# A change to a kernel

A Trainium2 kernel in raw Bass. Each change is traced through the code before it is run; then its result is given, and at the end why.

## The inputs

From the reference program:

~~~python
kernel_name = 'mk_gnn_preln_d2_gnn_r8_a943b3'
~~~

The reference program's inputs, by name, type and shape:

~~~text
x: float32 [1250, 512]
src: int32 [20000]
dst: int32 [20000]
edge_attr_64: float32 [20000, 64]
L0_gnn_W1: float32 [1088, 512]
L0_gnn_b1: float32 [512]
L0_gnn_W2: float32 [512, 512]
L0_gnn_b2: float32 [512]
L0_gnn_W3: float32 [1024, 512]
L0_gnn_b3: float32 [512]
L0_gnn_W4: float32 [512, 512]
L0_gnn_b4: float32 [512]
L0_gnn_gamma: float32 [512]
L0_gnn_beta: float32 [512]
L1_gnn_W_self: float32 [512, 512]
L1_gnn_W_neigh: float32 [512, 512]
L1_gnn_bias: float32 [512]
L1_gnn_gamma: float32 [512]
L1_gnn_beta: float32 [512]
~~~

## The kernel

This version passes the check below. Parts that the changes do not touch are left out, as marked.

~~~python
from contextlib import ExitStack
import numpy as np
import concourse.bass as bass
from concourse import mybir
F32 = mybir.dt.float32
F32R = mybir.dt.float32r
I32 = mybir.dt.int32
BF16 = mybir.dt.bfloat16
ALU = mybir.AluOpType
ACT = mybir.ActivationFunctionType
AX = mybir.AxisListType
P = 128
D = 512
C = D // P
DE = 64
N_NODES = 1250
N_EDGES = 20000
NT = -(-N_NODES // P)
NP = NT * P
NG = NT // 2
ET = -(-N_EDGES // P)
ET += ET % 2
EP = ET * P
PAIRS = ET // 2
QUADS = -(-ET // 4)
LAST_QUAD = ET - 4 * (QUADS - 1)
GW = 2 * P
LAST_BASE = NP - P
EPS = 1e-5
EXP_CAP = float(2.0 ** 30)
Z_CAP = 20.0
LN2 = float(np.log(2.0))
SET_NAME = "natural_log_exp_and_others"
W_ORDER = ["W1a", "W1b", "W3a", "W2", "W3b", "W4", "Ws", "Wn"]
W_SLOT = {"W1a": 0, "W1b": 1, "W3a": 2, "W2": 3, "W3b": 0, "W4": 1, "Ws": 2, "Wn": 3}
def build(nc, x, src_t, dst_t, dst_r, ea_t, ident_d, iota_d, w, v, out):
    assert NT % 2 == 0 and PAIRS % 2 == 1 and PAIRS >= 7 and QUADS % 2 == 0
    def scratch(name, shape, dt=F32):
        return nc.dram_tensor(name, shape, dt, kind="Internal").ap()
    tab_a = scratch("tab_a", [NP, D])
    tab_b = scratch("tab_b", [NP, D])
    tab_h = scratch("tab_h", [NP, D])
    tab_h2 = scratch("tab_h2", [NP, D])
    base_d = scratch("base_d", [1, QUADS], I32)
    span_d = scratch("span_d", [1, QUADS], I32)
    ctx = ExitStack()
    with ctx:
        top = [-(-nc.sbuf_base // 64) * 64]
        def sb(name, shape, dt=F32):
            size = int(np.prod(shape[1:])) * (2 if dt == BF16 else 4)
            t = nc.alloc_sbuf_tensor_at(name, shape, dt, offset=top[0])
            top[0] += -(-size // 64) * 64
            assert top[0] <= nc.sbuf_usable_end, (name, top[0])
            return t
        def sem(name):
            return ctx.enter_context(nc.semaphore(name))
# ... lines 57 to 69 left out
        iota = sb("iota", [P, P])
        windows = sb("windows", [P, NT])
        src_i = sb("src_i", [P, 4 * QUADS], I32)
        dst_i = sb("dst_i", [P, 4 * QUADS], I32)
        dst_f = sb("dst_f", [P, 4 * QUADS])
        dst_rel = sb("dst_rel", [P, 4 * QUADS])
        base_b = sb("base_b", [P, QUADS], I32)
        span_row = sb("span_row", [1, QUADS], I32)
        span_max = sb("span_max", [1, 1], I32)
        phase = top[0]
        w1c_raw = sb("w1c_raw", [P, D])
        b2raw = sb("b2raw", [P, D])
        b1b = sb("b1b", [P, D])
        xin = [sb(f"xin{j}", [P, D]) for j in range(2)]
        hout = [sb(f"hout{j}", [P, D]) for j in range(2)]
        hT_hi = sb("hT_hi", [P, C, GW], F32R)
        hT_lo = sb("hT_lo", [P, C, GW], F32R)
        a_sb = [sb(f"a_sb{j}", [P, D]) for j in range(2)]
        b_sb = [sb(f"b_sb{j}", [P, D]) for j in range(2)]
        dr = sb("dr", [QUADS, 4 * P], I32)
        dr_min = sb("dr_min", [QUADS, 1])
        dr_max = sb("dr_max", [QUADS, 1])
        dr_base = sb("dr_base", [QUADS, 1], I32)
        dr_span = sb("dr_span", [QUADS, 1], I32)
        bn0 = sb("bn0", [P, 2, 6])
        mv0 = sb("mv0", [P, 2, 2])
        rs0 = sb("rs0", [P, 2, 4])
        top[0] = phase
        ga = [sb(f"ga{q}", [P, 2, D]) for q in range(2)]
        gb = [sb(f"gb{q}", [P, 2, D]) for q in range(2)]
        idx_ab = [sb(f"idx_ab{q}", [P, 4], I32) for q in range(2)]
        r1 = sb("r1", [P, 2, D])
        r2 = [sb(f"r2{q}", [P, 2, D]) for q in range(2)]
        h1f = sb("h1f", [P, 2, D])
        h1_hi = [sb(f"h1_hi{q}", [P, C, GW], F32R) for q in range(2)]
        h1_lo = [sb(f"h1_lo{q}", [P, C, GW], F32R) for q in range(2)]
        ea_raw = [sb(f"ea_raw{q}", [P, GW]) for q in range(2)]
        ea_st = [sb(f"ea_st{q}", [P, GW], F32R) for q in range(2)]
        onehot = [sb(f"onehot{j}", [P, P]) for j in range(4)]
        end1 = top[0]
        top[0] = phase
        x1 = sb("x1", [P, NT, D])
        g_hi = sb("g_hi", [P, C, GW], F32R)
        g_lo = sb("g_lo", [P, C, GW], F32R)
        z3 = sb("z3", [P, 2, D])
        r3 = sb("r3", [P, 2, D])
        u_hi = sb("u_hi", [P, C, GW], F32R)
        u_lo = sb("u_lo", [P, C, GW], F32R)
        xt = [sb(f"xt{j}", [P, D]) for j in range(2)]
        ht = [sb(f"ht{j}", [P, D]) for j in range(2)]
        h2o = [sb(f"h2o{j}", [P, D]) for j in range(2)]
        bn2 = sb("bn2", [P, 2, 6])
        mv2 = sb("mv2", [P, 2, 2])
        rs2 = sb("rs2", [P, 2, 4])
        gr = [z3[:, 0, :], z3[:, 1, :], r3[:, 0, :], r3[:, 1, :]]
        idx_r = [sb(f"idx_r{h}", [P, 4], I32) for h in range(2)]
        one3 = [sb(f"one3{j}", [P, P]) for j in range(4)]
        count3 = [sb(f"count3{j}", [P, P], BF16) for j in range(4)]
        psum = ctx.enter_context(nc.psum_tensor("psum", [P, 8, D], F32))
        s_const = sem("const_in")
        s_wraw = [sem(f"w_raw_in{i}") for i in range(2)]
        s_xin = [sem(f"x_in{j}") for j in range(2)]
        s_tabh = [sem(f"h_stored{j}") for j in range(2)]
        s_taba = [sem(f"a_stored{j}") for j in range(2)]
        s_tabb = [sem(f"b_stored{j}") for j in range(2)]
        s_based = sem("base_stored")
        s_basein = sem("base_in")
        s_ga = [[sem(f"a_rows{q}{j}") for j in range(2)] for q in range(2)]
        s_gb = [[sem(f"b_rows{q}{j}") for j in range(2)] for q in range(2)]
        s_ea = [sem(f"edge_attr_in{q}") for q in range(2)]
        s_ht2 = [sem(f"node_rows_in{j}") for j in range(2)]
        s_h2st = [sem(f"h2_stored{j}") for j in range(2)]
        s_gr = [sem(f"h2_rows{j}") for j in range(4)]
        s_out = [sem(f"out_stored{j}") for j in range(2)]
        s_b2clear = sem("b2_rows_cleared")
        s_ones = sem("ones_set")
        s_ones_r = sem("ones_r_set")
        s_apart = sem("apart")
        s_b2 = sem("b2_steps")
        s_whi = sem("w_hi_ready")
        s_wlo = sem("w_lo_ready")
        s_ix = sem("index_steps")
        s_bn = sem("ln0_stats")
        s_mv = sem("ln0_moments")
        s_ln = sem("ln0_log")
        s_rstd = sem("ln0_rstd")
        s_nmr = sem("ln0_shift")
        s_h = sem("h_ready")
        s_hTp = sem("hT_in_psum")
        s_hThi = sem("hT_hi_ready")
        s_hT = sem("hT_ready")
        s_aps = sem("a_in_psum")
        s_bps = sem("b_in_psum")
        s_aev = sem("a_copied")
        s_bev = sem("b_copied")
        s_pps = sem("p_in_psum")
        s_pev = sem("p_copied")
        s_idx = sem("gather_index")
        s_eahi = sem("edge_attr_hi")
        s_east = sem("edge_attr_split")
        s_ab = sem("a_plus_b")
        s_pre1 = sem("z1_in_psum")
        s_e1, s_c1, s_q1, s_l1, s_x1 = (sem(f"mish1_{k}") for k in ("exp", "cap", "square", "log", "quotient"))
        s_h1 = sem("h1_chunks")
        s_h1hi = sem("h1_hi_ready")
        s_h1s = sem("h1_split")
        s_pre2 = sem("z2_in_psum")
        s_e2, s_c2, s_q2, s_l2, s_x2 = (sem(f"mish2_{k}") for k in ("exp", "cap", "square", "log", "quotient"))
        s_msg = sem("messages")
        s_hot = sem("onehot_ready")
        s_seg = sem("segment_in_psum")
        s_agg = sem("segment_added")
        s_edge_done = sem("agg_complete")
        s_pe_edge = sem("pe_edges_done")
        s_ghi = sem("agg_hi")
        s_gs = sem("agg_split")
        s_z3p = sem("z3_in_psum")
        s_z3 = sem("z3_ready")
# ... lines 188 to 209 left out
        s_hot3 = sem("onehot3_ready")
        s_seg3 = sem("segment3_in_psum")
        s_agg3 = sem("segment3_added")
        s_n3 = sem("neighbours_complete")
# ... lines 214 to 230 left out
        def since(eng, s, value):
            if not isinstance(value, int) or value > 0:
                eng.wait_ge(s, value)
        def over_groups(eng, body):
            body(0)
            with eng.Fori(1, NG) as g:
                body(g)
        def apart(eng):
            eng.sem_inc(s_apart, 1)
        def three_pass(pe, o, a_hi, a_lo, b_hi, b_lo, first, last):
            pe.matmul(o, a_hi, b_hi, start=first, stop=False)
            pe.matmul(o, a_hi, b_lo, start=False, stop=False)
            return pe.matmul(o, a_lo, b_hi, start=False, stop=last)
        @block.sync
        def _(sp):
            def load_w(k):
                if k >= 2:
                    sp.wait_ge(s_wlo, k - 1)
                sp.dma_start(w_raw[k % 2][:], w[W_ORDER[k]].rearrange("(c p) n -> p c n", p=P)
                             ).then_inc(s_wraw[k % 2], 16)
# ... lines 251 to 258 left out
            sp.dma_start(iota[:], iota_d[:, 0:P].partition_broadcast(P)).then_inc(s_const, 16)
            sp.dma_start(windows[:], iota_d[:, P:].partition_broadcast(P)).then_inc(s_const, 16)
            sp.dma_start(b1b[:], v["b1"].partition_broadcast(P)).then_inc(s_const, 16)
            for k in vec:
# ... lines 263 to 273 left out
            def stores(g, last):
                for j in range(2):
                    n = 2 * g + j
                    sp.wait_ge(s_h, n + 1)
                    sp.dma_start(tab_h[bass.ds(n * P, P), :], hout[j][:]).then_inc(s_tabh[j], 16)
                    if not last:
                        sp.dma_start(xin[j][:], x[bass.ds((n + 2) * P, P), :]).then_inc(s_xin[j], 16)
                for j in range(2):
# ... lines 282 to 291 left out
            sp.dma_start(span_row[:], span_d).then_inc(s_basein, 16)
            with sp.Fori(0, NG - 1) as g:
                stores(g, False)
            stores(NG - 1, True)
            def load_ea(m, c):
                p = 2 * m + c
                for half in range(2):
                    sp.dma_start(ea_raw[c % 2][half * DE:(half + 1) * DE, :],
                                 ea_t[:, bass.ds(p * GW, GW)]).then_inc(s_ea[c % 2], 16)
# ... lines 301 to 307 left out
            for k in (4, 5, 6):
                load_w(k)
            with sp.Fori(1, (PAIRS - 1) // 2) as m:
                for c in range(2):
                    sp.wait_ge(s_east, 2 * m + c - 1)
# ... lines 313 to 318 left out
            def rows_in(g):
                for j in range(2):
                    n = 2 * g + j
                    sp.dma_start(xt[j][:], x[bass.ds(n * P, P), :]).then_inc(s_ht2[j], 16)
                    sp.dma_start(ht[j][:], tab_h[bass.ds(n * P, P), :]).then_inc(s_ht2[j], 16)
            def h2_out(g):
                for j in range(2):
                    n = 2 * g + j
                    sp.wait_ge(s_h2, n + 1)
                    sp.dma_start(tab_h2[bass.ds(n * P, P), :], h2o[j][:]).then_inc(s_h2st[j], 16)
            rows_in(0)
            with sp.Fori(0, NG - 1) as g:
                h2_out(g)
                sp.wait_ge(s_x1r, 2 * g + 2)
                rows_in(g + 1)
            h2_out(NG - 1)
            with sp.Fori(0, NG) as g:
                for j in range(2):
                    n = 2 * g + j
# ... lines 338 to 343 left out
        def _(pool):
# ... lines 345 to 347 left out
            def split_w(k):
                slot = W_SLOT[W_ORDER[k]]
                pool.wait_ge(s_whi, k + 1)
                pool.tensor_tensor(w_lo[slot][:], w_raw[k % 2][:], w_hi[slot][:].bitcast(F32),
                                   ALU.subtract).then_inc(s_wlo, 1)
            for k in range(4):
                split_w(k)
            def gather(m, c):
# ... lines 356 to 359 left out
                pool.wait_ge(s_idx, 2 * p + 2)
                apart(pool)
                for j in range(2):
                    pool.indirect_dma_start(
                        out=ga[q][:, j, :], out_offset=None, in_=tab_a,
                        in_offset=bass.IndirectOffsetOnAxis(ap=idx_ab[q][:, j:j + 1], axis=0)
                    ).then_inc(s_ga[q][j], 16)
                    pool.indirect_dma_start(
                        out=gb[q][:, j, :], out_offset=None, in_=tab_b,
                        in_offset=bass.IndirectOffsetOnAxis(ap=idx_ab[q][:, 2 + j:3 + j], axis=0)
                    ).then_inc(s_gb[q][j], 16)
            for j in range(2):
                pool.wait_ge(s_tabh[j], 16 * NG)
                pool.wait_ge(s_taba[j], 16 * NG)
                pool.wait_ge(s_tabb[j], 16 * NG)
            pool.wait_ge(s_pev, NG)
            gather(0, 0)
            gather(0, 1)
            for k in (4, 5, 6):
                split_w(k)
            def h1_low(m, c):
                p = 2 * m + c
                pool.wait_ge(s_h1hi, p + 1)
                pool.tensor_tensor(h1_lo[c % 2][:], h1f[:].rearrange("p a b -> p (a b)").rearrange(
                    "p (c e) -> p c e", c=C), h1_hi[c % 2][:].bitcast(F32), ALU.subtract).then_inc(s_h1s, 1)
            def step(m, c, more=True):
                p = 2 * m + c
                if more:
                    pool.wait_ge(s_pre1, p + 1)
                    gather(m, c + 2)
                h1_low(m, c)
            with pool.Fori(0, (PAIRS - 3) // 2) as m:
                step(m, 0)
                step(m, 1)
            step((PAIRS - 3) // 2, 0)
            step((PAIRS - 3) // 2, 1, False)
            step((PAIRS - 1) // 2, 0, False)
            split_w(7)
            with pool.Fori(0, NG) as g:
                for j in range(2):
                    n = 2 * g + j
                    pool.wait_ge(s_ht2[j], 32 * g + 32)
                    pool.tensor_tensor(ht[j][:], ht[j][:], vec["b4"][:], ALU.add).then_inc(s_hb, 1)
                    pool.tensor_tensor(xt[j][:], xt[j][:], vec["beta0"][:], ALU.add).then_inc(s_xb, 1)
            for j in range(2):
                pool.wait_ge(s_h2st[j], 16 * NG)
            def gather3(quad, h, count=4, first=False):
                t = 4 * quad
                if not first:
                    pool.wait_ge(s_seg3, t - 3)
                pool.tensor_copy(idx_r[h][:, 0:count], src_i[:, bass.ds(t, count)]).then_inc(s_idx3, 1)
                for j in range(count):
                    if j == 0:
                        pool.wait_ge(s_idx3, quad + 1)
                    elif not first:
                        pool.wait_ge(s_seg3, t + j - 3)
                    apart(pool)
                    pool.indirect_dma_start(
                        out=gr[j], out_offset=None, in_=tab_h2,
                        in_offset=bass.IndirectOffsetOnAxis(ap=idx_r[h][:, j:j + 1], axis=0)).then_inc(s_gr[j], 16)
            gather3(0, 0, first=True)
            gather3(1, 1)
            with pool.Fori(1, ET // 8) as k:
                for h in range(2):
                    gather3(2 * k + h, h)
            for quad in range(ET // 8 * 2, -(-ET // 4)):
                gather3(quad, quad % 2, min(4, ET - 4 * quad))
            with pool.Fori(0, NT) as n:
                pool.tensor_tensor(x1[:, bass.ds(n, 1), :].rearrange("p a d -> p (a d)"),
                                   x1[:, bass.ds(n, 1), :].rearrange("p a d -> p (a d)"),
                                   vec["beta1"][:], ALU.add).then_inc(s_xb4, 1)
        @block.scalar
        def _(act):
            act.preload_act_table_set(SET_NAME)
            def nodes0(g):
                for j in range(2):
                    n = 2 * g + j
                    act.wait_ge(s_mv, n + 1)
                    act.activation(rs0[:, j, 0:1], mv0[:, j, 1:2], ACT.Ln, bias=EPS).then_inc(s_ln, 1)
                    act.wait_ge(s_ln, n + 1)
                    act.activation(rs0[:, j, 1:2], rs0[:, j, 0:1], ACT.Exp, scale=-0.5).then_inc(s_rstd, 1)
                    act.wait_ge(s_nmr, n + 1)
                    since(act, s_tabh[j], 16 * g)
                    act.activation(hout[j][:], xin[j][:], ACT.Relu, bias=rs0[:, j, 2:3],
                                   scale=rs0[:, j, 1:2]).then_inc(s_h, 1)
                for j in range(2):
                    n = 2 * g + j
                    act.wait_ge(s_aps, n + 1)
                    since(act, s_taba[j], 16 * g)
                    act.activation(a_sb[j][:], psum[:, 2 + j, :], ACT.Copy).then_inc(s_aev, 1)
                act.wait_ge(s_pps, g + 1)
                for c in range(C):
                    ins = act.activation(keep[:, bass.ds(g, 1), c * GW:(c + 1) * GW].rearrange("p a d -> p (a d)"),
                                         psum[:, 6 + c // 2, (c % 2) * GW:(c % 2 + 1) * GW],
                                         ACT.Identity, bias=b3col[:, c:c + 1])
                ins.then_inc(s_pev, 1)
            over_groups(act, nodes0)
            def e1(m, c):
                act.wait_ge(s_pre1, 2 * m + c + 1)
                act.activation(r1[:], psum[:, 0:2, :], ACT.Exp).then_inc(s_e1, 1)
            def sq1(m, c):
                act.wait_ge(s_c1, 2 * m + c + 1)
                act.activation(r1[:], r1[:], ACT.Square, bias=1.0).then_inc(s_q1, 1)
            def ln1(m, c):
                act.wait_ge(s_q1, 2 * m + c + 1)
                act.activation(r1[:], r1[:], ACT.Ln, bias=1.0).then_inc(s_l1, 1)
            def x1q(m, c):
                act.wait_ge(s_l1, 2 * m + c + 1)
                act.activation(r1[:], r1[:], ACT.Exp, bias=LN2, scale=-1.0).then_inc(s_x1, 1)
            def e2(m, c):
                act.wait_ge(s_pre2, 2 * (2 * m + c) + 2)
                q = c % 2
                act.activation(r2[q][:], psum[:, 2 + 2 * q:4 + 2 * q, :], ACT.Exp, scale=-1.0).then_inc(s_e2, 1)
            def sq2(m, c):
                act.wait_ge(s_c2, 2 * m + c + 1)
                act.activation(r2[c % 2][:], r2[c % 2][:], ACT.Square, bias=1.0).then_inc(s_q2, 1)
            def ln2(m, c):
                act.wait_ge(s_q2, 2 * m + c + 1)
                act.activation(r2[c % 2][:], r2[c % 2][:], ACT.Ln, bias=1.0).then_inc(s_l2, 1)
            def x2q(m, c):
                act.wait_ge(s_l2, 2 * m + c + 1)
                act.activation(r2[c % 2][:], r2[c % 2][:], ACT.Exp, bias=LN2, scale=-1.0).then_inc(s_x2, 1)
            def step(m, c):
                e1(m, c + 1)
                sq2(m, c - 1)
                sq1(m, c + 1)
                ln2(m, c - 1)
                ln1(m, c + 1)
                x1q(m, c + 1)
                x2q(m, c - 1)
                e2(m, c)
# ... lines 491 to 495 left out
            e2(0, 0)
            with act.Fori(0, (PAIRS - 3) // 2) as m:
                step(m, 1)
                step(m, 2)
# ... lines 500 to 507 left out
            def rstd(n, j, s_m, s_l, s_r, k):
                act.wait_ge(s_m, k)
                act.activation(rs2[:, j, 0:1], mv2[:, j, 1:2], ACT.Ln, bias=EPS).then_inc(s_l, 1)
                act.wait_ge(s_l, k)
                act.activation(rs2[:, j, 1:2], rs2[:, j, 0:1], ACT.Exp, scale=-0.5).then_inc(s_r, 1)
            def nodes2(g):
                act.wait_ge(s_c3, g + 1)
                act.activation(r3[:], r3[:], ACT.Exp).then_inc(s_e3, 1)
                act.wait_ge(s_e3, g + 1)
                act.activation(r3[:], r3[:], ACT.Square, bias=1.0).then_inc(s_q3, 1)
                act.wait_ge(s_q3, g + 1)
                act.activation(r3[:], r3[:], ACT.Ln, bias=1.0).then_inc(s_l3, 1)
                act.wait_ge(s_l3, g + 1)
                act.activation(r3[:], r3[:], ACT.Exp, bias=LN2, scale=-1.0).then_inc(s_x3, 1)
                for j in range(2):
                    n = 2 * g + j
# ... lines 524 to 529 left out
            over_groups(act, nodes2)
            with act.Fori(0, NG) as g:
                for j in range(2):
                    rstd(None, j, s_mv4, s_ln4, s_rstd4, 2 * g + j + 1)
        @block.vector
        def _(dve):
            dve.memset(ones_r[:].bitcast(F32), 1.0).then_inc(s_ones_r, 1)
            def split_w(k):
                slot = W_SLOT[W_ORDER[k]]
                dve.wait_ge(s_wraw[k % 2], 16 * (k // 2 + 1))
                dve.tensor_copy(w_hi[slot][:], w_raw[k % 2][:]).then_inc(s_whi, 1)
            N_CONST = 16 * (1 + 3 + 2 + 1 + len(vec) + C + 2 + 2)
            def ln0(g, j):
                n = 2 * g + j
                dve.wait_ge(s_xin[j], 16 * g + 16)
                apart(dve)
                dve.bn_stats(bn0[:, j, :], xin[j][:]).then_inc(s_bn, 1)
                dve.wait_ge(s_bn, n + 1)
                apart(dve)
                dve.bn_aggr(mv0[:, j, :], bn0[:, j, :]).then_inc(s_mv, 1)
                dve.wait_ge(s_rstd, n + 1)
                dve.wait_ge(s_mv, n + 1)
                dve.tensor_scalar(rs0[:, j, 2:3], mv0[:, j, 0:1], -1.0, rs0[:, j, 1:2],
                                  ALU.mult, ALU.mult).then_inc(s_nmr, 1)
# ... lines 554 to 575 left out
            dve.wait_ge(s_ix, 2)
            dve.tensor_scalar(dr_min[:], dr_min[:], float(LAST_BASE), None, ALU.min).then_inc(s_ix, 1)
            dve.wait_ge(s_ix, 3)
            dve.tensor_copy(dr_base[:], dr_min[:]).then_inc(s_ix, 1)
            dve.tensor_tensor(dr_span[:], dr_max[:], dr_min[:], ALU.subtract).then_inc(s_ix, 1)
            dve.tensor_copy(w1c_hi[:], w1c_raw[:]).then_inc(s_b2, 1)
            dve.tensor_scalar(b2rows[:], b2raw[:], -1.0, None, ALU.mult).then_inc(s_b2, 1)
            dve.wait_ge(s_b2, 2)
            dve.tensor_tensor(w1c_lo[:], w1c_raw[:], w1c_hi[:].bitcast(F32), ALU.subtract).then_inc(s_b2, 1)
# ... lines 585 to 598 left out
            def ea_split(m, c):
                q = c % 2
                p = 2 * m + c
                dve.wait_ge(s_ea[q], 32 * (m + c // 2) + 32)
                dve.tensor_copy(ea_st[q][:], ea_raw[q][:]).then_inc(s_eahi, 1)
                dve.wait_ge(s_eahi, p + 1)
                dve.tensor_tensor(ea_st[q][DE:P, :], ea_raw[q][DE:P, :], ea_st[q][DE:P, :].bitcast(F32),
                                  ALU.subtract).then_inc(s_east, 1)
            def ab_sum(m, c):
                q = c % 2
                for j in range(2):
                    dve.wait_ge(s_ga[q][j], 16 * (m + c // 2) + 16)
                    dve.wait_ge(s_gb[q][j], 16 * (m + c // 2) + 16)
                dve.tensor_tensor(ga[q][:], ga[q][:], gb[q][:], ALU.add).then_inc(s_ab, 1)
            def cap1(m, c):
                dve.wait_ge(s_e1, 2 * m + c + 1)
                dve.tensor_scalar(r1[:], r1[:], EXP_CAP, None, ALU.min).then_inc(s_c1, 1)
            def cap2(m, c):
                dve.wait_ge(s_e2, 2 * m + c + 1)
                dve.tensor_scalar(r2[c % 2][:], r2[c % 2][:], EXP_CAP, None, ALU.min).then_inc(s_c2, 1)
            def tail1(m, c):
                p = 2 * m + c
                dve.wait_ge(s_x1, p + 1)
                since(dve, s_h1s, p)
                for b in range(2):
                    dve.scalar_tensor_tensor(h1f[:, b, :], r1[:, b, :], 1.0, psum[:, b, :],
                                             ALU.subtract, ALU.mult).then_inc(s_h1, 1)
            def h1_high(m, c, first=False):
                p = 2 * m + c
                dve.wait_ge(s_h1, 2 * p + 2)
                if not first:
                    dve.wait_ge(s_pre2, 2 * p - 2)
                dve.tensor_copy(h1_hi[c % 2][:].rearrange("p c e -> p (c e)"),
                                h1f[:].rearrange("p a b -> p (a b)")).then_inc(s_h1hi, 1)
            def tail2(m, c):
                q = c % 2
                dve.wait_ge(s_x2, 2 * m + c + 1)
                for j in range(2):
                    dve.scalar_tensor_tensor(r2[q][:, j, :], r2[q][:, j, :], 1.0, psum[:, 2 + 2 * q + j, :],
                                             ALU.subtract, ALU.mult).then_inc(s_msg, 1)
            def edges(sorted_tiles):
                def hots(m, c):
                    p = 2 * m + c
                    for j in range(2):
                        dve.tensor_scalar(onehot[2 * (c % 2) + j][:], iota[:, 0:P],
                                          dst_rel[:, bass.ds(2 * p + j, 1)], None, ALU.is_equal).then_inc(s_hot, 1)
                def add(m, c):
                    p = 2 * m + c
                    base = dve.value_load(base_b[0:1, bass.ds(m + c // 2, 1)], min_val=0, max_val=LAST_BASE)
                    dve.wait_ge(s_seg, p + 1)
                    dve.wait_ge(s_agg, p)
                    dst = aggT[:, 0:C, bass.ds(base, P)]
                    dve.tensor_tensor(dst, dst, psum[:, 6 + c % 2, :].rearrange("p (c e) -> p c e", c=C),
                                      ALU.add).then_inc(s_agg, 1)
                def every_window(m, c):
                    p = 2 * m + c
                    for j in range(2):
                        t = 2 * p + j
                        with dve.Fori(0, NT // 2) as k:
                            for b in range(2):
                                nth = t * NT + 2 * k + b
                                dve.wait_ge(s_agg, nth + 1)
                                dve.tensor_scalar(onehot[b][:], iota[:], windows[:, bass.ds(2 * k + b, 1)],
                                                  dst_f[:, bass.ds(t, 1)], ALU.add, ALU.is_equal).then_inc(s_hot, 1)
                                dve.wait_ge(s_seg, nth + 1)
# ... lines 664 to 666 left out
                add_up = add if sorted_tiles else every_window
                def step(m, c, begun=2, last=False, ea=True, ab=True):
                    if not last:
                        cap1(m, c + 1)
                    if begun >= 2:
# ... lines 672 to 676 left out
                    if ab:
                        ab_sum(m, c + 2)
                    if not last:
                        tail1(m, c + 1)
                        h1_high(m, c + 1, begun == 0)
                    if begun >= 1:
                        tail2(m, c - 1)
                    cap2(m, c)
                if not sorted_tiles:
                    dve.sem_inc(s_agg, 1)
                cap1(0, 0)
# ... lines 688 to 703 left out
                add_up(mm, 4)
                dve.wait_ge(s_agg, PAIRS if sorted_tiles else ET * NT + 1)
            ea_split(0, 0)
            ea_split(0, 1)
# ... lines 708 to 719 left out
            split_w(7)
            dve.memset(z3[:, 0, 0:1], 0.0).then_inc(s_edge_done, 1)
            dve.wait_ge(s_edge_done, 1)
            def group2(g):
                since(dve, s_z3p, g)
                src = aggT[:, 0:C, bass.ds(g * GW, GW)]
                dve.tensor_copy(g_hi[:], src).then_inc(s_ghi, 1)
                dve.wait_ge(s_ghi, g + 1)
                dve.tensor_tensor(g_lo[:], src, g_hi[:].bitcast(F32), ALU.subtract).then_inc(s_gs, 1)
                dve.wait_ge(s_z3p, g + 1)
                dve.tensor_tensor(z3[:].rearrange("p a b -> p (a b)"),
                                  keep[:, bass.ds(g, 1), :].rearrange("p a d -> p (a d)"),
                                  psum[:, 0:2, :].rearrange("p a b -> p (a b)"), ALU.add).then_inc(s_z3, 1)
                dve.wait_ge(s_z3, g + 1)
                dve.tensor_scalar(r3[:], z3[:], Z_CAP, None, ALU.min).then_inc(s_c3, 1)
                dve.wait_ge(s_x3, g + 1)
                dve.scalar_tensor_tensor(r3[:], r3[:], 1.0, z3[:], ALU.subtract, ALU.mult).then_inc(s_u, 1)
                dve.wait_ge(s_u, g + 1)
                dve.tensor_copy(u_hi[:].rearrange("p c e -> p (c e)"),
                                r3[:].rearrange("p a b -> p (a b)")).then_inc(s_uhi, 1)
                dve.wait_ge(s_uhi, g + 1)
                dve.tensor_tensor(u_lo[:].rearrange("p c e -> p (c e)"), r3[:].rearrange("p a b -> p (a b)"),
# ... lines 742 to 774 left out
                for j in range(2):
# ... lines 776 to 778 left out
                    dve.wait_ge(s_h2T, n + 1)
                    dve.tensor_copy(u_hi[:, :, part], pt).then_inc(s_h2hi, 1)
                    dve.wait_ge(s_h2hi, n + 1)
                    dve.tensor_tensor(u_lo[:, :, part], pt, u_hi[:, :, part].bitcast(F32),
# ... lines 783 to 791 left out
            def seg3(b):
                return psum[:, 2 * b:2 * b + 2, :].rearrange("p a b -> p (a b)")[:, 0:(C + 1) * P].rearrange(
                    "p (c e) -> p c e", c=C + 1)
            def hot(t, j):
                for one in (one3, count3):
                    ins = dve.tensor_scalar(one[j][:], iota[:], dst_rel[:, bass.ds(t, 1)], None, ALU.is_equal)
                ins.then_inc(s_hot3, 1)
            def neighbours(sorted_tiles):
                if sorted_tiles:
                    def add(quad, b, count=4, more=4):
                        for j in range(4):
                            if j < more:
                                dve.wait_ge(s_seg3, 4 * quad + j + 1)
                                hot(4 * quad + j + 4, j)
                            if j == 0:
                                base = dve.value_load(base_b[0:1, bass.ds(quad, 1)], min_val=0, max_val=LAST_BASE)
                        dve.wait_ge(s_seg3, 4 * quad + count)
                        dve.wait_ge(s_agg3, quad)
                        dst = aggT[:, :, bass.ds(base, P)]
                        dve.tensor_tensor(dst, dst, seg3(b), ALU.add).then_inc(s_agg3, 1)
                    for j in range(4):
                        hot(j, j)
                    for b in range(2):
                        add(b, b)
                    with dve.Fori(1, (QUADS - 2) // 2) as k:
                        for b in range(2):
                            add(2 * k + b, b)
                    add(QUADS - 2, 0, more=LAST_QUAD)
                    add(QUADS - 1, 1, count=LAST_QUAD, more=0)
                    dve.wait_ge(s_agg3, QUADS)
                else:
                    dve.sem_inc(s_agg3, 1)
                    with dve.Fori(0, ET) as t:
                        with dve.Fori(0, NT // 2) as k:
                            for b in range(2):
                                nth = t * NT + 2 * k + b
                                dve.wait_ge(s_agg3, nth + 1)
                                for one in (one3, count3):
                                    ins = dve.tensor_scalar(one[b][:], iota[:], windows[:, bass.ds(2 * k + b, 1)],
                                                            dst_f[:, bass.ds(t, 1)], ALU.add, ALU.is_equal)
                                ins.then_inc(s_hot3, 1)
                                dve.wait_ge(s_deg, nth + 1)
                                dst = aggT[:, :, bass.ds((2 * k + b) * P, P)]
                                dve.tensor_tensor(dst, dst, seg3(b), ALU.add).then_inc(s_agg3, 1)
                    dve.wait_ge(s_agg3, ET * NT + 1)
            with dve.If(widest < P):
                neighbours(True)
            with dve.Else():
                neighbours(False)
            deg = aggT[:, C, :]
            dve.wait_ge(s_n3, 1)
            dve.tensor_scalar(deg, deg, 1.0, None, ALU.max).then_inc(s_mean, 1)
            dve.wait_ge(s_mean, 1)
            dve.reciprocal(deg, deg).then_inc(s_mean, 1)
# ... lines 846 to 849 left out
            def nodes4(g):
                part = aggT[:, 0:C, bass.ds(g * GW, GW)]
                since(dve, s_nps, 2 * g)
                dve.tensor_copy(g_hi[:], part).then_inc(s_mhi, 1)
                dve.wait_ge(s_mhi, g + 1)
                dve.tensor_tensor(g_lo[:], part, g_hi[:].bitcast(F32), ALU.subtract).then_inc(s_ms, 1)
                for j in range(2):
                    n = 2 * g + j
# ... lines 858 to 862 left out
                    dve.wait_ge(s_h4, n + 1)
                    apart(dve)
                    dve.bn_stats(bn2[:, j, :], ht[j][:]).then_inc(s_bn4, 1)
                    dve.wait_ge(s_bn4, n + 1)
                    apart(dve)
                    dve.bn_aggr(mv2[:, j, :], bn2[:, j, :]).then_inc(s_mv4, 1)
                    dve.wait_ge(s_mv4, n + 1)
# ... lines 870 to 880 left out
        def _(pe):
            def square(o, lhs_hi, lhs_lo, name, e0, first=True, last=True):
                slot = W_SLOT[name]
                for c in range(C):
                    cols = slice(e0, e0 + P)
                    mm = three_pass(pe, o, lhs_hi[:, c, cols], lhs_lo[:, c, cols], w_hi[slot][:, c, :],
                                    w_lo[slot][:, c, :], first and c == 0, last and c == C - 1)
                return mm
            def turned(bank, name, rhs_hi, rhs_lo):
                slot = W_SLOT[name]
                for f in range(C):
                    o = psum[:, bank + f // 2, (f % 2) * GW:(f % 2 + 1) * GW]
                    for c in range(C):
                        cols = slice(f * P, (f + 1) * P)
                        mm = three_pass(pe, o, w_hi[slot][:, c, cols], w_lo[slot][:, c, cols], rhs_hi[:, c, :],
                                        rhs_lo[:, c, :], c == 0, c == C - 1)
                return mm
# ... lines 898 to 922 left out
            pe.wait_ge(s_ones_r, 1)
            def z1(m, c, first=False):
                p = 2 * m + c
                q = c % 2
                pe.wait_ge(s_east, p + 1)
                pe.wait_ge(s_ab, p + 1)
                for f in range(C):
                    if not first and f % 2 == 0:
                        pe.wait_ge(s_h1, 2 * p - 1 + f // 2)
                    cols = slice(f * P, (f + 1) * P)
                    at = (f % 2) * GW
                    o = psum[:, f // 2, at:at + GW]
                    pe.matmul(o, w1c_hi[:, cols], ea_st[q][:], start=True, stop=False)
                    pe.matmul(o, w1c_lo[:, cols], ea_st[q][:], start=False, stop=False)
                    for j in range(2):
                        oj = psum[:, f // 2, at + j * P:at + (j + 1) * P]
                        mm = pe.matmul(oj, ga[q][:, j, cols], ident[:], is_transpose=True, start=False, stop=j == 1)
                mm.then_inc(s_pre1, 1)
            def z2(m, c, early=False):
                p = 2 * m + c
                q = c % 2
                slot = W_SLOT["W2"]
                pe.wait_ge(s_h1hi, p + 1)
                if not early:
                    pe.wait_ge(s_msg, 2 * p - 2)
                for j in range(2):
                    o = psum[:, 2 + 2 * q + j, :]
                    pe.matmul(o, ones_r[:], b2rows[:], start=True, stop=False)
                    for k in range(C):
                        for part in (w_hi, w_lo):
                            pe.matmul(o, h1_hi[q][:, k, j * P:(j + 1) * P], part[slot][:, k, :],
                                      start=False, stop=False)
                pe.wait_ge(s_h1s, p + 1)
                for j in range(2):
                    for k in range(C):
                        mm = pe.matmul(psum[:, 2 + 2 * q + j, :], h1_lo[q][:, k, j * P:(j + 1) * P],
                                       w_hi[slot][:, k, :], start=False, stop=k == C - 1)
                    mm.then_inc(s_pre2, 1)
            def edges(sorted_tiles):
                def sums(m, c, first=False):
                    p = 2 * m + c
                    q = c % 2
                    pe.wait_ge(s_msg, 2 * p + 2)
                    pe.wait_ge(s_hot, 2 * p + 2)
                    if not first:
                        pe.wait_ge(s_agg, p - 1)
                    for f in range(C):
                        for j in range(2):
                            mm = pe.matmul(psum[:, 6 + q, f * P:(f + 1) * P], r2[q][:, j, f * P:(f + 1) * P],
                                           onehot[2 * q + j][:], start=j == 0, stop=j == 1)
                    mm.then_inc(s_seg, 1)
                def every_window(m, c, first=False):
                    p = 2 * m + c
                    q = c % 2
                    for j in range(2):
                        t = 2 * p + j
                        pe.wait_ge(s_msg, t + 1)
                        apart(pe)
                        with pe.Fori(0, NT // 2) as k:
                            for b in range(2):
                                pe.wait_ge(s_hot, t * NT + 2 * k + b + 1)
                                for f in range(C):
                                    mm = pe.matmul(psum[:, 6 + b, f * P:(f + 1) * P],
                                                   r2[q][:, j, f * P:(f + 1) * P], onehot[b][:],
                                                   start=True, stop=True)
                                mm.then_inc(s_seg, 1)
                add_up = sums if sorted_tiles else every_window
                def step(m, c, more=True):
                    add_up(m, c - 2)
                    z2(m, c)
                    if more:
                        z1(m, c + 2)
                z1(0, 1)
                z2(0, 0, early=True)
                z1(0, 2)
                z2(0, 1, early=True)
                z1(0, 3)
                add_up(0, 0, first=True)
                z2(0, 2)
                z1(0, 4)
                mm = (PAIRS - 3) // 2
                with pe.Fori(1, mm) as m:
                    step(m, 1)
                    step(m, 2)
                step(mm, 1, more=False)
                step(mm, 2, more=False)
                add_up(mm, 1)
                add_up(mm, 2)
            z1(0, 0, first=True)
            pe.wait_ge(s_ix, 6)
            widest = pe.value_load(span_max[:], min_val=0, max_val=NP)
            with pe.If(widest < P):
                edges(True)
            with pe.Else():
                edges(False)
            pe.sem_inc(s_pe_edge, 1)
            pe.wait_ge(s_wlo, 5)
            def nodes2(g):
                pe.wait_ge(s_gs, g + 1)
                since(pe, s_z3, g)
                turned(0, "W3b", g_hi, g_lo).then_inc(s_z3p, 1)
                pe.wait_ge(s_us, g + 1)
                pe.wait_ge(s_wlo, 6)
                for j in range(2):
                    since(pe, s_y, 2 * g)
                    square(psum[:, 2 + j, :], u_hi, u_lo, "W4", j * P).then_inc(s_o4, 1)
                for j in range(2):
                    pe.wait_ge(s_h2, 2 * g + j + 1)
                    since(pe, s_h2s, 2 * g)
                    for c in range(C):
                        tr = pe.transpose(psum[:, 4 + j, c * P:(c + 1) * P], h2o[j][:, c * P:(c + 1) * P], ident[:])
                    tr.then_inc(s_h2T, 1)
                pe.wait_ge(s_wlo, 7)
                for j in range(2):
                    pe.wait_ge(s_h2s, 2 * g + j + 1)
                    since(pe, s_q, 2 * g)
                    square(psum[:, 6 + j, :], u_hi, u_lo, "Ws", j * P).then_inc(s_qps, 1)
            over_groups(pe, nodes2)
            def sum3(j, hot, b, first=True, last=True):
                for f in range(C):
                    pe.matmul(psum[:, 2 * b, f * P:(f + 1) * P], gr[j][:, f * P:(f + 1) * P], one3[hot][:],
                              start=first and f == 0, stop=last and f == C - 1)
                return pe.matmul(psum[:, 2 * b + 1, 0:P], ones_b[:], count3[hot][:], start=first, stop=last)
            pe.wait_ge(s_q, NT)
            def quad3(quad, b, count=4, early=False):
                if not early:
                    pe.wait_ge(s_agg3, quad - 1)
                for j in range(count):
                    pe.wait_ge(s_gr[j], 16 * (quad + 1))
                    pe.wait_ge(s_hot3, 4 * quad + j + 1)
                    sum3(j, j, b, j == 0, j == count - 1).then_inc(s_seg3, 1)
            def neighbours(sorted_tiles):
                if sorted_tiles:
                    for b in range(2):
                        quad3(b, b, early=True)
                    with pe.Fori(1, (QUADS - 2) // 2) as k:
                        for b in range(2):
                            quad3(2 * k + b, b)
                    quad3(QUADS - 2, 0)
                    quad3(QUADS - 1, 1, LAST_QUAD)
                else:
                    def windows(t, j, use):
                        pe.wait_ge(s_gr[j], 16 * use)
                        apart(pe)
                        with pe.Fori(0, NT // 2) as k:
                            for b in range(2):
                                pe.wait_ge(s_hot3, t * NT + 2 * k + b + 1)
                                sum3(j, b, b).then_inc(s_deg, 1)
                        pe.wait_ge(s_deg, t * NT + NT)
                        pe.sem_inc(s_seg3, 1)
                    with pe.Fori(0, ET // 4) as k:
                        for j in range(4):
                            windows(4 * k + j, j, k + 1)
                    for j in range(ET % 4):
                        windows(ET // 4 * 4 + j, j, ET // 4 + 1)
            with pe.If(widest < P):
                neighbours(True)
            with pe.Else():
                neighbours(False)
            pe.sem_inc(s_n3, 1)
            pe.wait_ge(s_wlo, 8)
            def nodes4(g):
                pe.wait_ge(s_ms, g + 1)
                for j in range(2):
                    since(pe, s_h4, 2 * g)
                    square(psum[:, 4 + j, :], g_hi, g_lo, "Wn", j * P).then_inc(s_nps, 1)
            over_groups(pe, nodes4)
def kernel(x, src, dst, edge_attr_64, L0_gnn_W1, L0_gnn_b1, L0_gnn_W2, L0_gnn_b2, L0_gnn_W3, L0_gnn_b3,
           L0_gnn_W4, L0_gnn_b4, L0_gnn_gamma, L0_gnn_beta, L1_gnn_W_self, L1_gnn_W_neigh, L1_gnn_bias,
           L1_gnn_gamma, L1_gnn_beta):
    import concourse.bacc as bacc
    from concourse.bass_utils import run_bass_kernel_spmd
    W1, W3 = np.asarray(L0_gnn_W1), np.asarray(L0_gnn_W3)
    row = lambda a: np.ascontiguousarray(np.asarray(a).reshape(1, -1))
    pad_edges = QUADS * 4 * P - N_EDGES
    src_p = np.concatenate([np.asarray(src), np.zeros(pad_edges, np.int32)])
    dst_p = np.concatenate([np.asarray(dst), np.full(pad_edges, N_NODES, np.int32)])
    ea = np.concatenate([np.asarray(edge_attr_64), np.zeros((EP - N_EDGES, DE), np.float32)])
    arrays = {
        "x": np.concatenate([np.asarray(x), np.zeros((NP - N_NODES, D), np.float32)]),
        "src_t": np.ascontiguousarray(src_p.reshape(4 * QUADS, P).T),
        "dst_t": np.ascontiguousarray(dst_p.reshape(4 * QUADS, P).T),
        "dst_r": np.ascontiguousarray(dst_p.reshape(QUADS, 4 * P)),
        "ea_t": np.ascontiguousarray(ea.T),
        "ident_d": np.eye(P, dtype=np.float32),
        "iota_d": np.concatenate([np.arange(P), P * np.arange(NT)]).astype(np.float32).reshape(1, -1),
    }
    weights = {
        "W1a": W1[0:D], "W1b": W1[D:2 * D], "W1c": W1[2 * D:], "W2": L0_gnn_W2, "W3a": W3[0:D], "W3b": W3[D:],
        "W4": L0_gnn_W4, "Ws": np.asarray(L1_gnn_W_self).T, "Wn": np.asarray(L1_gnn_W_neigh).T,
    }
    vectors = {
        "b1": L0_gnn_b1, "b2": L0_gnn_b2, "b3": L0_gnn_b3, "b4": L0_gnn_b4, "gamma0": L0_gnn_gamma,
        "beta0": L0_gnn_beta, "bias1": L1_gnn_bias, "gamma1": L1_gnn_gamma, "beta1": L1_gnn_beta,
    }
    arrays.update({f"w_{k}": np.ascontiguousarray(a) for k, a in weights.items()})
    arrays.update({f"v_{k}": row(a) for k, a in vectors.items()})
    nc = bacc.Bacc("TRN2", target_bir_lowering=False, num_devices=1)
    aps = {k: nc.dram_tensor(k, a.shape, mybir.dt.from_np(a.dtype), kind="ExternalInput").ap()
           for k, a in arrays.items()}
    out = nc.dram_tensor("out", [NP, D], F32, kind="ExternalOutput").ap()
# ... lines 1124 to 1128 left out
~~~

## The check

Each version is built for the chip and then run in the instruction-level simulator with its race detector on. The run must end, and the outputs must be finite and agree with the reference within bounds. A version can fail by a data race, a semaphore race, a deadlock, NaN or inf, wrong values, a read of memory that it has not written, or a refusal by the build. The simulator fills memory that was never written with NaN and refuses most reads of bytes that still belong to an earlier tile.

## Change 1, to the kernel above

~~~diff
--- before.py
+++ after.py
@@ -121,7 +121,9 @@
         bn2 = sb("bn2", [P, 2, 6])
         mv2 = sb("mv2", [P, 2, 2])
         rs2 = sb("rs2", [P, 2, 4])
-        gr = [z3[:, 0, :], z3[:, 1, :], r3[:, 0, :], r3[:, 1, :]]
+        gr = [a[:, j, :] for a in (z3, r3) for j in range(2)]
+        gr += [a[:].bitcast(F32).rearrange("p c e -> p (c e)")[:, j * D:(j + 1) * D]
+               for a in (g_hi, g_lo) for j in range(2)]
         idx_r = [sb(f"idx_r{h}", [P, 4], I32) for h in range(2)]
         one3 = [sb(f"one3{j}", [P, P]) for j in range(4)]
         count3 = [sb(f"count3{j}", [P, P], BF16) for j in range(4)]
@@ -139,7 +141,7 @@
         s_ea = [sem(f"edge_attr_in{q}") for q in range(2)]
         s_ht2 = [sem(f"node_rows_in{j}") for j in range(2)]
         s_h2st = [sem(f"h2_stored{j}") for j in range(2)]
-        s_gr = [sem(f"h2_rows{j}") for j in range(4)]
+        s_gr = [sem(f"h2_rows{j}") for j in range(8)]
         s_out = [sem(f"out_stored{j}") for j in range(2)]
         s_b2clear = sem("b2_rows_cleared")
         s_ones = sem("ones_set")
@@ -406,19 +408,17 @@
             def gather3(quad, h, count=4, first=False):
                 t = 4 * quad
                 if not first:
-                    pool.wait_ge(s_seg3, t - 3)
+                    pool.wait_ge(s_seg3, t - 4)
                 pool.tensor_copy(idx_r[h][:, 0:count], src_i[:, bass.ds(t, count)]).then_inc(s_idx3, 1)
                 for j in range(count):
                     if j == 0:
                         pool.wait_ge(s_idx3, quad + 1)
-                    elif not first:
-                        pool.wait_ge(s_seg3, t + j - 3)
-                    apart(pool)
+                        apart(pool)
                     pool.indirect_dma_start(
-                        out=gr[j], out_offset=None, in_=tab_h2,
-                        in_offset=bass.IndirectOffsetOnAxis(ap=idx_r[h][:, j:j + 1], axis=0)).then_inc(s_gr[j], 16)
+                        out=gr[4 * h + j], out_offset=None, in_=tab_h2,
+                        in_offset=bass.IndirectOffsetOnAxis(ap=idx_r[h][:, j:j + 1], axis=0)).then_inc(s_gr[4 * h + j], 16)
             gather3(0, 0, first=True)
-            gather3(1, 1)
+            gather3(1, 1, first=True)
             with pool.Fori(1, ET // 8) as k:
                 for h in range(2):
                     gather3(2 * k + h, h)
@@ -1044,22 +1044,23 @@
                               start=first and f == 0, stop=last and f == C - 1)
                 return pe.matmul(psum[:, 2 * b + 1, 0:P], ones_b[:], count3[hot][:], start=first, stop=last)
             pe.wait_ge(s_q, NT)
-            def quad3(quad, b, count=4, early=False):
+            def quad3(use, b, count=4, early=False):
+                quad = 2 * use + b
                 if not early:
                     pe.wait_ge(s_agg3, quad - 1)
                 for j in range(count):
-                    pe.wait_ge(s_gr[j], 16 * (quad + 1))
+                    pe.wait_ge(s_gr[4 * b + j], 16 * (use + 1))
                     pe.wait_ge(s_hot3, 4 * quad + j + 1)
-                    sum3(j, j, b, j == 0, j == count - 1).then_inc(s_seg3, 1)
+                    sum3(4 * b + j, j, b, j == 0, j == count - 1).then_inc(s_seg3, 1)
             def neighbours(sorted_tiles):
                 if sorted_tiles:
                     for b in range(2):
-                        quad3(b, b, early=True)
+                        quad3(0, b, early=True)
                     with pe.Fori(1, (QUADS - 2) // 2) as k:
                         for b in range(2):
-                            quad3(2 * k + b, b)
-                    quad3(QUADS - 2, 0)
-                    quad3(QUADS - 1, 1, LAST_QUAD)
+                            quad3(k, b)
+                    quad3((QUADS - 2) // 2, 0)
+                    quad3((QUADS - 2) // 2, 1, LAST_QUAD)
                 else:
                     def windows(t, j, use):
                         pe.wait_ge(s_gr[j], 16 * use)
@@ -1070,11 +1071,11 @@
                                 sum3(j, b, b).then_inc(s_deg, 1)
                         pe.wait_ge(s_deg, t * NT + NT)
                         pe.sem_inc(s_seg3, 1)
-                    with pe.Fori(0, ET // 4) as k:
-                        for j in range(4):
-                            windows(4 * k + j, j, k + 1)
-                    for j in range(ET % 4):
-                        windows(ET // 4 * 4 + j, j, ET // 4 + 1)
+                    with pe.Fori(0, ET // 8) as k:
+                        for j in range(8):
+                            windows(8 * k + j, j, k + 1)
+                    for j in range(ET % 8):
+                        windows(ET // 8 * 8 + j, j, ET // 8 + 1)
             with pe.If(widest < P):
                 neighbours(True)
             with pe.Else():
~~~

### Trace

1. The diff, hunk by hunk.
 - `gr` grows from four views (z3, r3) to eight. The new ones are F32 bitcasts of g_hi and g_lo, flattened and cut into D columns.
 - `s_gr` grows from 4 to 8 semaphores.
 - `gather3`: the entry wait goes from `t - 3` to `t - 4`. The per-tile `s_seg3` waits and their `apart` go. The target becomes `gr[4 * h + j]` with `s_gr[4 * h + j]`. Quad 1 is now called with `first=True`.
 - `quad3` takes `use` and forms `quad = 2 * use + b`. It reads slot `4 * b + j` and waits for `16 * (use + 1)`.
 - The sorted `neighbours` passes 0, k and `(QUADS - 2) // 2`.
 - The unsorted path loops by 8 instead of 4.

2. Constants. 20000 / 128 rounds up to 157, made even: ET = 158. PAIRS = 79, QUADS = 40, LAST_QUAD = 158 - 156 = 2. ET // 8 = 19, ET % 8 = 6, NT = 10, NG = 5.

3. Shapes of the new views. g_hi is `[P, C, GW]` = 4 x 256 = 1024 columns = 2 x D. The flattening is contiguous, so j = 0 is 0:512 and j = 1 is 512:1024. Order: gr[4], gr[5] in g_hi and gr[6], gr[7] in g_lo, no overlap. No memory is allocated.
 Both tab_h2 and the view are F32, so the gather makes no cast; a float32r destination would have counted as one, but the bitcast removes it, and Pool is the issuing engine anyway. `sum3` multiplies `gr[j]` as F32 by `one3` as F32, so the operand types match.

4. Could a gather land in g_hi or g_lo while nodes2 still needs them? gather3(0) and gather3(1) follow `pool.wait_ge(s_h2st[j], 16 * NG)` for both j. The last h2 store follows `sp.wait_ge(s_h2, n + 1)` with n = 9. That h2 row comes from W4, whose matmul waits `s_us` of g = 4. That split follows `s_u`, after `s_x3`, after `s_c3`, after `s_z3`, after `dve.wait_ge(s_z3p, g + 1)`. The s_z3p increment sits on the final matmul of `turned(0, "W3b", g_hi, g_lo)`, the last printed reader, and the Trainium skill says TensorE matmuls complete in program order. The DVE read of g_hi that makes g_lo ends before, since PE waits `s_gs`. Parts of group2 are left out; the printed lines use u_hi and u_lo for the h2 split. The chain covers all five groups.

5. Does quad 1 need the wait it lost? Formerly `s_seg3 >= 1`. It now writes idx_r[1] and gr[4..7], for which there is no earlier gather. Does idx_r[1] overlap an edge buffer? From `phase`: x1 20480, g and z3 and r3 and u 24576, giving 45056; xt, ht, h2o 12288, giving 57344; three 64-byte pads give 57536; idx_r[0] at 57536 and idx_r[1] at 57600. The edge layout ends at 16384 + 128 + 4096 + 8192 + 4096 + 16384 + 4096 + 2048 = 55424. The node layout has 30720 before `dr`, then 2048 and a few small pads. Neither reaches 57600.

6. Slot reuse in the sorted path, with numbers.
 - Quad 2 (h = 0, t = 8): wait `s_seg3 >= 4`. PE issues tiles in order, so 4 means tiles 0..3, all of quad 0. Slots 0..3 are free. PE also had to wait `s_gr[0..3] >= 16`, so quad 0's DMAs have finished reading idx_r[0].
 - Quad 3 (h = 1, t = 12): wait 8, tiles 0..7, slots 4..7 and idx_r[1] free.
 - Quad 20 (t = 80): wait 76, which is quads 0..18; quad 18 used the same slots.
 - Quad 38 (t = 152): wait 148, quads 0..36. Quad 39 (t = 156, count 2): wait 152, quads 0..37; it fills slots 4 and 5.
 The removed per-tile waits were `t + j - 3`, at most t, protecting single-buffered slots. With slots alternating by parity, t - 4 covers every slot of quad - 2.

7. `apart` removed for j > 0. It stood behind a wait on every trip. Now only j = 0 has a wait and keeps `apart(pool)`; the other DMAs follow a DMA. All four read idx_r[h], whose tensor_copy is complete at `wait_ge(s_idx3, quad + 1)`: quad 0 gives 1, quad 1 gives 2, quad 39 gives 40, one increment per call. No wait reads s_apart in the printed lines.

8. Semaphore values at PE. `s_gr[4b + j]` rises by 16 per quad of parity b. Quad 0 and 1: use 0, wait 16. Fori k = 1..18: quads 2k + b, wait 16(k + 1). At k = 18: quads 36 and 37, wait 304, the 19th gather. Then use (40 - 2) // 2 = 19: quads 38 and 39, wait 320, the 20th. Slots 6 and 7 are not waited on in quad 39. Could a later gather's partial increments meet an earlier wait? The next gather into a slot is issued only after `s_seg3` shows its tile consumed, hence after PE passed that wait. One DMA is in flight per semaphore, which satisfies the warning about sharing one.

9. The one-hot side. `sum3(4 * b + j, j, b, ...)` keeps `hot = j`, so one3[j] and count3[j] stay four deep; `hot(4 * quad + j + 4, j)` follows `s_seg3 >= 4 * quad + j + 1`. `quad` inside quad3 is still the absolute number, so the `s_hot3` and `s_agg3` waits are unchanged. PSUM banks 2b and 2b + 1 keep the same `s_agg3 >= quad - 1` guard.

10. Deadlock in the sorted path? Gather q needs PE's quad q - 2. PE's quad q needs gather q, `s_hot3` and `s_agg3 >= q - 1`. DVE's add of quad q needs PE's tiles of q. Every edge goes to an earlier or the same quad without return; the order is acyclic.

11. Unsorted path. Tile t lies in quad t // 4 with h its parity, so its slot is 4h + t % 4 = t % 8. `windows(8 * k + j, j, k + 1)` matches for t = 0..151. The rest: j = 0..5 gives t = 152..157, slots 0..5, use 20, as Pool filled them. `pe.wait_ge(s_deg, t * NT + NT)` stands before `pe.sem_inc(s_seg3, 1)`, so a trailing sequencer increment does not overtake the matmuls. Gather quad 2 waits for 4, supplied by windows 0..3.

12. nodes4 rewrites g_hi. `dve.tensor_copy(g_hi[:], part)` comes after `s_agg3 >= 40`. The last add waited `s_seg3 >= 4 * 39 + 2` = 158, so every matmul reading gr[4..7] is done, and every gather was consumed by PE before. In the unsorted path `s_agg3 >= ET * NT + 1` follows all `s_deg`. The later F32R matmul reads bytes that DVE rewrote as F32R.

13. Pool's beta1 add on x1 has no wait of its own. Its order came from `s_seg3`, since PE passes `wait_ge(s_q, NT)` before any sum3. Quad 39 still waits for 152, so that ordering remains.

14. Build limits. Four more semaphores against the 256 on the core, of which some are reserved: the printed declarations stay below that, though some are left out. A builder rule on F32 writes into an F32R tensor would be the one objection; `ones_r[:].bitcast(F32)` is written so and then read as F32R. A DMA write is a different writer, and the Trainium skill does not say; later F32R reads see DVE's rounded write.

15. Weighing. No printed line gives a fault. The riskiest new access is the early gather of quad 1 into g_hi and g_lo, closed by the `s_h2st` waits reaching back to `s_z3p`. Next is slot reuse, closed by `pool.wait_ge(s_seg3, t - 4)`. The forecast is a pass, with some doubt left for the unseen lines and the F32R bitcast.

Verdict before the run: it passes the check (chance of passing: 86 in 100).

### Result

The version passed the check.

## Why change 1 passed

A near version failed with a data race:

~~~text
RaceCondition: Single-core race (core 0)
WRITE(u_hi_131) without proper synchronization with prior op READ(u_hi_131) which is PE instruction #4968, but this WRITE is only synchronized with PE instructions through #4958. The current op is SDMA packets on SWDGE queue 0 (qPoolDynamic) engines 0,1,2,3,4,5,6,7,8,9,10,11,12,13,14,15 (#320 on engine 0).
Prior Instruction I-5012 :  PE Matmult out=[dt.float32@psum_set+3072:[[4096, 128], [1, 512]]] in=[dt.float32r@w_lo2_55_set:[[2048, 128], [1, 512]], dt.float32r@u_hi_131_set:[[1024, 128], [1, 128]]] start_tensor_calc=False stop_tensor_calc=False tile_size=(128, 128) tile_position=(0, 0) 
[cut]
~~~

From that version to this one:

~~~diff
--- before.py
+++ after.py
@@ -124,5 +124,5 @@
         gr = [a[:, j, :] for a in (z3, r3) for j in range(2)]
         gr += [a[:].bitcast(F32).rearrange("p c e -> p (c e)")[:, j * D:(j + 1) * D]
-               for a in (u_hi, u_lo) for j in range(2)]
+               for a in (g_hi, g_lo) for j in range(2)]
         idx_r = [sb(f"idx_r{h}", [P, 4], I32) for h in range(2)]
         one3 = [sb(f"one3{j}", [P, P]) for j in range(4)]
~~~

The riskiest new access is the early gather of quad 1. With `first=True` it no longer waits for any `s_seg3`, so only Pool's `pool.wait_ge(s_h2st[j], 16 * NG)` orders it after the node phase. The line that keeps it right is `for a in (g_hi, g_lo) for j in range(2)`. In `nodes2` the last reader of those tiles is `turned(0, "W3b", g_hi, g_lo).then_inc(s_z3p, 1)`. DVE waits for `s_z3p` before making z3, and the W4 product and the h2 rows follow from it. A finished h2 store therefore implies that this read is over.

The near version puts the same slots in `u_hi, u_lo`. Those tiles have a later reader: after the h2 split, PE runs `square(psum[:, 6 + j, :], u_hi, u_lo, "Ws", j * P)`. The store needs only `s_h2`, so it does not wait for that product. The message names this matmul: `w_lo2` is slot 2, which is Ws, and output offset 3072 is bank 6. The SWDGE write was ordered only through PE #4958, while the read is #4968. That the writer is quad 1's gather is likely; the message does not name the quad.

The deciding rule, that with no drain or barrier between them a DMA write needs a wait reaching a compute engine's last read of its bytes, comes from the code's waits and the message.

On a chip. No chip run of this version is shown, and a pass in the simulator leaves that open.

The trace in hindsight. The forecast was right, and step 4 decided it: it followed the h2 store waits back to `s_z3p`.

Step 7 is false in "It stood behind a wait on every trip". For quad 0, called with `first=True`, the old `elif not first` gave tiles 1 to 3 no wait, yet `apart(pool)` ran for them; the conclusion stands.

The layout sums of step 5 (57600 against 55424) and the counts 304, 320, 152 and 158 recount correctly.

Steps 4 and 13 lean on left-out lines for what raises `s_h2` and `s_q`. The pass settles step 14's doubt, for this build and simulator, about the gather from `tab_h2`, an Internal tensor, writing the F32 view of an F32R tile. The unsorted path of step 11 is not shown to have run.

To carry over. When a gather is given retired buffers and an early wait is dropped, find each buffer's last reader and check that the remaining waits reach it. Here the stored h2 rows cover the readers of `g_hi` but not the later Ws product that reads `u_hi`.
